# A change to a kernel

A Trainium2 kernel in Tile for eight cores. Each change is traced through the code before it is run; then its result is given, and at the end why.

## The inputs

From the reference program:

~~~python
kernel_name = 'mk_recurrent_d1_jaxref_r8_d59457'
~~~

The reference program's inputs, by name, type and shape, before any split over the cores:

~~~text
L0_attn_x: bfloat16 [4, 1024, 256]
L0_attn_l_q1: bfloat16 [8]
L0_attn_l_k1: bfloat16 [8]
L0_attn_l_q2: bfloat16 [8]
L0_attn_l_k2: bfloat16 [8]
L0_attn_wq: bfloat16 [512, 256]
L0_attn_wk: bfloat16 [512, 256]
L0_attn_wv: bfloat16 [256, 256]
L0_attn_wo: bfloat16 [256, 256]
L0_ffn_router_weight: bfloat16 [8, 256]
L0_ffn_router_bias: bfloat16 [8]
L0_ffn_gate_up_proj: bfloat16 [8, 256, 512]
L0_ffn_gate_up_proj_bias: bfloat16 [8, 512]
L0_ffn_down_proj: bfloat16 [8, 256, 256]
L0_ffn_down_proj_bias: bfloat16 [8, 256]
~~~

## The kernel

This version passes the check below. Lines that stand in the diff are not repeated here, as marked.

~~~python
import math
from contextlib import ExitStack
import ml_dtypes
import numpy as np
import concourse.bass as bass
import concourse.tile as tile
from concourse import mybir
from concourse.kernels.custom_comms.mesh import tile_mesh_allgather_device
BF = mybir.dt.bfloat16
F16 = mybir.dt.float16
F32 = mybir.dt.float32
I32 = mybir.dt.int32
ALU = mybir.AluOpType
AF = mybir.ActivationFunctionType
AX = mybir.AxisListType
L_INIT = 0.8 - 0.6 * math.exp(-0.3)
SCALE = 1.0 / math.sqrt(32.0)
T7 = math.tanh(0.851 * 7.0)
RSQRT_MAGIC = 0x5F3759DF
Y_LO, Y_HI = 1e-29, 1e32
def input_shard_spec():
    return {"L0_attn_x": (("core_a", "core_b"), None, None)}
def _consts():
    ident = np.eye(128, dtype=np.float32)
    tris, nats, natf = [], [], []
    for par in (0, 1):
        kg = np.arange(128)
        qg = 2 * np.arange(64) + par
        vis = kg[:, None] <= qg[None, :]
        tris.append(np.concatenate([vis, vis], 1).astype(np.float32))
        nats.append(np.concatenate([np.where(vis.T, 0.0, -1e30)] * 2, 0).astype(np.float32))
        vf = np.arange(256)[None, :] <= (2 * np.arange(128) + par)[:, None]
        natf.append(np.where(vf, 0.0, -1e30).astype(np.float32))
    return ident, np.stack(tris), np.stack(nats), np.stack(natf)
def _rsqrt(nc, pool, y, v, shape, tag, iters):
    a = pool.tile(shape, F32, name=f"{tag}_a", tag=f"{tag}_a")
    nc.vector.tensor_scalar(y.bitcast(I32), v.bitcast(I32), -0.5, float(RSQRT_MAGIC), ALU.mult, ALU.add)
    for _ in range(iters):
        nc.vector.scalar_tensor_tensor(a[:], y, -0.5, y, ALU.mult, ALU.mult)
        nc.vector.tensor_tensor(a[:], a[:], v, ALU.mult)
        nc.vector.scalar_tensor_tensor(y, a[:], 1.5, y, ALU.add, ALU.mult)
def kernel(tc, ins, outs):
    nc = tc.nc
    V, A, G, PE, SP = nc.vector, nc.scalar, nc.gpsimd, nc.tensor, nc.sync
    ident_np, tri_np, nat_np, natf_np = _consts()
    bf = ml_dtypes.bfloat16
    c_ident = nc.inline_tensor(ident_np.astype(bf), name="c_ident")
    c_tri = nc.inline_tensor(tri_np.astype(bf), name="c_tri")
    c_nat = nc.inline_tensor(nat_np.astype(bf), name="c_nat")
    c_natf = nc.inline_tensor(natf_np.astype(bf), name="c_natf")
    x_in = ins["L0_attn_x"]
    out = outs[0]
    with ExitStack() as es:
        cp = es.enter_context(tc.tile_pool(name="cp", bufs=1))
        wk = es.enter_context(tc.tile_pool(name="wk", bufs=2))
        ps_sc = es.enter_context(tc.tile_pool(name="ps_sc", bufs=2, space=bass.MemoryType.PSUM))
        ps_1 = es.enter_context(tc.tile_pool(name="ps_1", bufs=1, space=bass.MemoryType.PSUM))
        dp = es.enter_context(tc.tile_pool(name="dp", bufs=1, space=bass.MemoryType.DRAM))
        def sc_tile():
            return ps_sc.tile([128, 2, 512], F32, name="sc", tag="sc")
        junk = cp.tile([128, 512], BF, name="junk")
        V.memset(junk[:], 0.0)
        jk = cp.tile([128, 1], F32, name="jk")
        V.memset(jk[:], 1.0)
        eps = cp.tile([128, 1], F32, name="eps")
        V.memset(eps[:], 1e-5)
        A.activation(jk[:], jk[:], AF.Sqrt)
        def warm(n):
# ... lines 69 to 75 stand in the diff
            SP.dma_start(xs[:, 2 * i:2 * i + 2], xv[:, 2 * i:2 * i + 2])
        ident = cp.tile([128, 128], BF, name="ident")
        A.dma_start(ident[:], c_ident[:, :])
        wq_n = cp.tile([128, 4, 256], BF, name="wq_n")
        wk_n = cp.tile([128, 4, 256], BF, name="wk_n")
        wv_n = cp.tile([128, 2, 256], BF, name="wv_n")
        wo_n = cp.tile([128, 2, 256], BF, name="wo_n")
        A.dma_start(wq_n[:], ins["L0_attn_wq"].rearrange("(t p) d -> p t d", p=128))
        A.dma_start(wk_n[:], ins["L0_attn_wk"].rearrange("(t p) d -> p t d", p=128))
        A.dma_start(wv_n[:], ins["L0_attn_wv"].rearrange("(t p) d -> p t d", p=128))
        par = SP.partition_id() & 1
        parv = V.partition_id() & 1
        nat = cp.tile([128, 128], BF, name="nat")
        tri = cp.tile([128, 128], BF, name="tri")
        SP.dma_start(nat[:], c_nat[bass.ds(par, 1)].rearrange("o p c -> (o p) c"))
        SP.dma_start(tri[:], c_tri[bass.ds(par, 1)].rearrange("o p c -> (o p) c"))
        rw_n = cp.tile([8, 256], BF, name="rw_n")
        SP.dma_start(rw_n[:], ins["L0_ffn_router_weight"][:, :])
        rb = cp.tile([8, 1], BF, name="rb")
        SP.dma_start(rb[:], ins["L0_ffn_router_bias"][:].unsqueeze(1))
        gu_in, dn_in = ins["L0_ffn_gate_up_proj"], ins["L0_ffn_down_proj"]
        gw = cp.tile([128, 8, 2, 512], BF, name="gw", tag="big")
        gb = cp.tile([128, 8, 512], BF, name="gb")
        dw = cp.tile([128, 8, 2, 256], BF, name="dw")
        gwm = cp.tile([128, 8, 2, 512], F16, name="gwm")
        gub = cp.tile([8, 512], BF, name="gub")
        gu16 = cp.tile([8, 512], F16, name="gu16")
        SP.dma_start(gub[:], ins["L0_ffn_gate_up_proj_bias"][:, :])
        gud = dp.tile([8, 512], F16, name="gud")
        G.tensor_copy(gu16[:, 0:512:2], gub[:, 0:512:2])
        G.tensor_scalar(gu16[:, 1:512:2], gub[:, 1:512:2], 1.0, None, ALU.add)
        SP.dma_start(gud[:], gu16[:])
        for e0 in (0, 2, 4, 6):
            es_ = slice(e0, e0 + 2)
            SP.dma_start(gb[:, es_], gu_in[e0:e0 + 2, 127, :].unsqueeze(0).to_broadcast([128, 2, 512]))
            SP.dma_start(gw[:, es_], gu_in[e0:e0 + 2].rearrange("e (h p) c -> p e h c", p=128))
            if e0 == 0:
                SP.dma_start(gwm[127:128, :, 0, :], gud[:].unsqueeze(0))
            SP.dma_start(dw[:, es_], dn_in[e0:e0 + 2].rearrange("e (h p) c -> p e h c", p=128))
            if e0 == 0:
                dnb = cp.tile([8, 256], BF, name="dnb")
                SP.dma_start(dnb[:], ins["L0_ffn_down_proj_bias"][:, :])
                lv = cp.tile([128, 4, 8], BF, name="lv")
                for i, n in enumerate(["L0_attn_l_q1", "L0_attn_l_k1", "L0_attn_l_q2", "L0_attn_l_k2"]):
                    SP.dma_start(lv[:, i], ins[n][:].partition_broadcast(128))
            if e0 == 2:
                SP.dma_start(wo_n[:], ins["L0_attn_wo"].rearrange("(t p) d -> p t d", p=128))
        xo = cp.tile([128, 4, 256], BF, name="xo")
        SP.dma_start(xo[:], x_in[0].rearrange("(m p two) d -> two p m d", m=4, two=2)[bass.ds(par, 1)].rearrange("o p m d -> (o p) m d"))
        natf = cp.tile([128, 256], BF, name="natf")
        SP.dma_start(natf[:], c_natf[bass.ds(par, 1)].rearrange("o p c -> (o p) c"))
        id16 = cp.tile([128, 128], F16, name="id16")
        G.tensor_copy(id16[:], ident[:])
        P0 = cp.tile([128, 16, 256], BF, name="P0")
        vv = cp.tile([128, 8, 8, 33], F16, name="vv")
        G.memset(vv[:, :, :, 32:33], 1.0)
        onesc = cp.tile([128, 128], F32, name="onesc")
        G.memset(onesc[:], -1.6 * SCALE / (128.0 * 8.0))
# ... lines 134 to 151 stand in the diff
        ve = cp.tile([128, 8], F32, name="ve")
        xn = cp.tile([128, 8, 256], F16, name="xn")
        xnT = cp.tile([128, 2, 8, 128], F16, name="xnT")
        xoT = cp.tile([128, 2, 512], F16, name="xoT")
        xoM = cp.tile([128, 2, 512], F16, name="xoM")
# ... lines 157 to 230 stand in the diff
            pb = psb[:].bitcast(BF).rearrange("p a b -> p (a b)").rearrange("p (g c q) -> p g c q", g=16, c=2)
            for r in range(4):
                for u in range(2):
                    PE.transpose(pb[:, 2 * r + u].rearrange("p c q -> p (c q)"), pn[:, r, u, :], ident[:])
            for c in range(2):
                V.tensor_copy(P0[:, :, 128:192].rearrange("p (u c r) q -> p c r u q", u=2, c=2)[:, c], pb[:, 0:8, c, :].rearrange("p (r u) q -> p r u q", u=2))
        def moe_weights(e, eng):
            for h, n in ((0, 127), (1, 128)):
                eng.tensor_tensor(gwm[0:n, e, h], gw[0:n, e, h], gb[0:n, e], ALU.subtract)
        gate = cp.tile([128, 4, 256], F16, name="gate")
        W = cp.tile([128, 8, 512], F16, name="W")
        wT = cp.tile([8, 512], F16, name="wT")
        dnb2 = cp.tile([8, 256], BF, name="dnb2")
        rwT = cp.tile([128, 2, 8], F16, name="rwT")
        wd = dp.tile([8, 512], F16, name="wd")
        def router_weights():
            rwm = cp.tile([8, 256], F16, name="rwm")
            rwf = cp.tile([8, 1], F32, name="rwf")
            G.tensor_copy(rwf[:], rw_n[:, 127:128])
            G.tensor_scalar(rwm[:], rw_n[:], rwf[:], None, ALU.subtract)
            G.tensor_copy(rwm[:, 127:128], rb[:])
            psr = ps_1.tile([128, 512], F32, name="psU", tag="psU")
            prv = psr[:].bitcast(F16)
            for h in range(2):
# ... lines 255 to 292 stand in the diff
            for dst, off in ((G_, 0), (U_, 1)):
                for m in range(2):
                    cols = bass.ds(256 * m + off, 128, 2)
                    for h in range(2):
                        PE.matmul(dst[:, m, :], gwm[:, e, h, cols], xoM[:, h, 256 * c:256 * c + 256], start=h == 0, stop=h == 1)
            th = wk.tile([128, 2, 256], F16, name="th")
            A.activation(th[:], G_[:], AF.Tanh, scale=0.851)
            V.tensor_scalar(th[:], th[:], T7, 1.0, ALU.min, ALU.add)
            gl = wk.tile([128, 2, 256], F16, name="gl")
            V.scalar_tensor_tensor(gl[:], G_[:], 7.0, th[:], ALU.min, ALU.mult)
            uc = wk.tile([128, 2, 256], F16, name="uc")
            V.tensor_scalar(uc[:], U_[:], 8.0, -6.0, ALU.min, ALU.max)
            uw = wk.tile([128, 2, 256], F16, name="uw")
# ... lines 306 to 314 stand in the diff
            th = wk.tile([128, 2, 256], F32, name="sth")
# ... lines 316 to 328 stand in the diff
            Pr[m] = [cp.tile([128, 2, 256 * (m + 1)], BF, name=f"P{m}_{i}") for i in range(NR)]
            for tl in Pr[m]:
                G.memset(tl[:, :, 0:64], 0.0)
        cnt = {1: 0, 2: 0, 3: 0}
        def pair_scores(m, pr):
            t, r0 = pr // 2, 2 * (pr % 2)
            if m == 0:
                P = P0[:, 2 * pr:2 * pr + 2, :]
            else:
                P = Pr[m][cnt[m] % NR]
                cnt[m] += 1
                P = P[:]
            order = [2 * m + 1, 2 * m] + list(range(2 * m))
            nb = (len(order) + 3) // 4
            for b in range(nb):
                blk = order[4 * b:4 * b + 4]
                ps = sc_tile()
                for i, j in enumerate(blk):
                    for r2 in range(2):
                        r = r0 + r2
                        lo = 64 if (j == 2 * m + 1 or m == 0) else 0
                        PE.matmul(ps[:, r2, 128 * i + lo:128 * i + 128], kT[32 * r:32 * r + 32, t, 128 * j:128 * j + 128],
                                  qT[32 * r:32 * r + 32, t, 128 * m + lo:128 * m + 128], start=True, stop=True, tile_position=(32 * r, 0))
                if m == 0:
                    A.activation(P.rearrange("p r (b x) -> p r b x", b=2)[:, :, :, 64:128], ps[:, :, 0:256].rearrange("p r (b x) -> p r b x", b=2)[:, :, :, 64:128], AF.Exp, bias=cb[:], scale=SCALE)
                    V.tensor_tensor(P[:, :, 64:128], P[:, :, 64:128], tri[:, 0:64].unsqueeze(1).to_broadcast([128, 2, 64]), ALU.mult)
                else:
                    lo = 64 if b == 0 else 0
                    n = 128 * len(blk)
                    A.activation(P[:, :, 512 * b + lo:512 * b + n], ps[:, :, lo:n], AF.Exp, bias=cb[:], scale=SCALE)
                    if b == 0:
                        V.tensor_tensor(P[:, :, 64:192], P[:, :, 64:192], tri[:].unsqueeze(1).to_broadcast([128, 2, 128]), ALU.mult)
            return P, order
        def pair_av(av, P, order, pr):
            for r2 in range(2):
                hv = (2 * pr + r2) % 8
                for i, j in enumerate(order):
                    PE.matmul(av[:, hv, :], P[:, r2, 128 * i:128 * i + 128], vv[:, j, hv, :], start=i == 0, stop=i == len(order) - 1)
# ... lines 367 to 373 stand in the diff
            le = cp.tile([128, 2], F32, name="le")
            V.tensor_tensor(lp[:], lv[:, 0:4:2], lv[:, 1:4:2], ALU.mult)
# ... lines 376 to 382 stand in the diff
            V.reciprocal(rs[:], Y[:, m, half])
            if half == 0:
                om = wk.tile([128, 8, 32], F32, name="om")
                V.tensor_tensor(om[:], av[:, :, 0:32], rs[:].unsqueeze(2).to_broadcast([128, 8, 32]), ALU.mult)
            else:
                V.tensor_scalar(rs[:], rs[:], nlam[:], None, ALU.mult)
                o2 = wk.tile([128, 8, 32], F32, name="o2")
                V.tensor_tensor(o2[:], av[:, :, 0:32], rs[:].unsqueeze(2).to_broadcast([128, 8, 32]), ALU.mult)
                V.tensor_tensor(om[:], om[:], o2[:], ALU.add)
            return om
        def attn_out(m, om):
            sq = wk.tile([128, 64, 4], F32, name="sq")
            omf = om[:].rearrange("p h d -> p (h d)")
            G.tensor_tensor(sq[:].rearrange("p g k -> p (g k)"), omf, omf, ALU.mult)
            ms = wk.tile([128, 64], F32, name="ms")
            V.tensor_reduce(ms[:], sq[:], AX.X, ALU.add)
            V.tensor_scalar(ms[:], ms[:], 0.25, 1e-6, ALU.mult, ALU.add)
            rr = wk.tile([128, 64], F32, name="rr")
            _rsqrt(nc, wk, rr[:], ms[:], [128, 64], "rms", 2)
            on = wk.tile([128, 64, 4], F16, name="on")
            V.tensor_tensor(on[:], omf.rearrange("p (g k) -> p g k", k=4), rr[:].unsqueeze(2).to_broadcast([128, 64, 4]), ALU.mult)
            pst = ps_1.tile([128, 8, 33], F32, name="psA", tag="psA")
            ptv = pst[:].rearrange("p a b -> p (a b)").bitcast(F16)
            onf = on[:].rearrange("p g k -> p (g k)")
            for h in range(2):
                PE.transpose(ptv[:, 128 * h:128 * h + 128], onf[:, 128 * h:128 * h + 128], id16[:])
            oT = wk.tile([128, 2, 128], F16, name="oT")
            V.tensor_copy(oT[:].rearrange("p a b -> p (a b)"), ptv[:, 0:256])
# ... lines 411 to 429 stand in the diff
            for half in range(2):
                av = ps_1.tile([128, 8, 33], F32, name="psA", tag="psA")
                for hv in range(8):
                    g = 8 * half + hv
                    t, r = g // 4, g % 4
                    ps = sc_tile()
                    pf = ps[:].rearrange("p a b -> p (a b)")
                    for j in range(nb):
                        PE.matmul(pf[:, 128 * j:128 * j + 128], qT[32 * r:32 * r + 32, t, 128 * m:128 * m + 128],
                                  kT[32 * r:32 * r + 32, t, 128 * j:128 * j + 128], start=True, stop=True, tile_position=(32 * r, 0))
                    fs = sm[:].rearrange("p a b c -> p (a b c)")
                    if m:
                        V.tensor_copy(fs[:, 0:256 * m], pf[:, 0:256 * m])
                    V.tensor_tensor(fs[:, 256 * m:256 * m + 256], pf[:, 256 * m:256 * m + 256], natf[:], ALU.add)
                    fm = wk.tile([128, 1], F32, name="fm")
                    V.tensor_reduce(fm[:], fs[:, 0:128 * nb], AX.X, ALU.max)
                    V.tensor_scalar(fs[:, 0:128 * nb], fs[:, 0:128 * nb], fm[:], None, ALU.subtract)
                    fp = pn[:].rearrange("p a b c -> p (a b c)")
                    A.activation(fp[:, 0:128 * nb], fs[:, 0:128 * nb], AF.Exp, scale=SCALE)
                    pst = sc_tile()
                    ptb = pst[:].bitcast(BF).rearrange("p a b -> p (a b)")
                    for j in range(nb):
                        PE.transpose(ptb[:, 128 * j:128 * j + 128], fp[:, 128 * j:128 * j + 128], ident[:])
                    ft = Pr[3][0][:, 0, :]
                    V.tensor_copy(ft[:, 0:128 * nb], ptb[:, 0:128 * nb])
                    for j in range(nb):
                        PE.matmul(av[:, hv, :], ft[:, 128 * j:128 * j + 128], vv[:, j, hv, :], start=j == 0, stop=j == nb - 1)
                om = half_out(m, half, av, om)
            attn_out(m, om)
        send = cp.tile([128, 4, 256], BF, name="send")
        every = cp.tile([128, 4, 8, 256], BF, name="every", tag="big")
        ov = out.rearrange("b (m p two) d -> m p b two d", m=4, two=2)
        def finish(ms):
            ms_ = slice(ms[0], ms[-1] + 1)
            for m in ms:
                tmp = wk.tile([128, 256], F16, name="tmp")
                V.tensor_tensor(tmp[:], satt[:, m], gate[:, m], ALU.mult)
                V.tensor_tensor(send[:, m, :], tmp[:], xo[:, m, :], ALU.add)
            with tc.collective(replica_groups=[list(range(8))], shared_outs=[every[:, m] for m in ms], sems=len(ms)) as cc:
                for i, m in enumerate(ms):
                    cc.remote_dma_broadcast_einops(every[:, m], send[:, m], remote_sem=cc.sems[i], repeat="R p f -> S p R f")
                for i, m in enumerate(ms):
                    cc.wait_inc(cc.sems[i], 16, acquire=[every[:, m]])
            for m in ms:
                SP.dma_start(ov[m], every[:, m].rearrange("p (b two) d -> p b two d", two=2))
        def guard(ms):
            n = len(ms)
            ok = wk.tile([128, 16 * n], F32, name="ok")
            okn = wk.tile([128, 1], F32, name="okn")
            flag = wk.tile([1, 1], I32, name="flag")
            Yf = Y[:, ms[0]:ms[-1] + 1].rearrange("p m u h -> p (m u h)")
            V.tensor_scalar(ok[:], Yf, Y_LO, None, ALU.is_ge)
            V.scalar_tensor_tensor(ok[:], Yf, Y_HI, ok[:], ALU.is_le, ALU.mult)
            V.tensor_reduce(okn[:], ok[:], AX.X, ALU.add)
            psf = ps_1.tile([128, 8, 33], F32, name="psA", tag="psA")
            PE.matmul(psf[0:1, 0, 0:1], okn[:], ones[:, 0:1], start=True, stop=True)
            V.tensor_copy(flag[:], psf[0:1, 0, 0:1])
            cnt_ok = nc.values_load(flag[0:1, 0:1], min_val=0, max_val=2048 * n)
            with tc.If(cnt_ok < 2048 * n, preferred_fallthrough_block=False):
                for m in ms:
                    attn_tile_exact(m)
        moe = moe_gen()
        state = {"w": 0.0, "r": 0}
        def advance(w, per, off, top):
            state["w"] += w
# ... lines 495 to 528 stand in the diff
        finish((2, 3))
~~~

## The check

Each version is built for the chip and then run in the instruction-level simulator with its race detector on. The run must end, and the outputs must be finite and agree with the reference within bounds. A version can fail by a data race, a semaphore race, a deadlock, NaN or inf, wrong values, a read of memory that it has not written, or a refusal by the build. The simulator fills memory that was never written with NaN and refuses most reads of bytes that still belong to an earlier tile. Tile gives a tile its slot at its first write; tiles of one tag take their slots in the order in which the code first writes them, while other ready work may be reordered; a deadlock over slots is found when the kernel is built.

## Change 1, to the kernel above

~~~diff
--- before.py
+++ after.py
@@ -69,7 +69,6 @@
             ps = ps_1.tile([128, 512], F32, name="psA", tag="psA")
             for _ in range(n):
                 PE.matmul(ps[:], junk[:, 0:128], junk[:], start=True, stop=True)
-        warm(8)
         xv = x_in[0].rearrange("(j p) d -> p j d", p=128)
         xs = cp.tile([128, 8, 256], BF, name="xs")
         for i in range(4):
@@ -134,18 +133,16 @@
         ones = cp.tile([128, 128], F32, name="ones")
         G.memset(ones[:], 1.0)
         G.memset(P0[:, :, 0:64], 0.0)
-        def transpose_weight(src, nt, name, scale=None):
-            dst = cp.tile([128, 2, nt * 128], F16 if scale else BF, name=name)
-            for h in range(2):
-                ps = sc_tile()
-                pv = ps[:].bitcast(BF).rearrange("p a b -> p (a b)")
-                for t in range(nt):
-                    PE.transpose(pv[:, t * 128:(t + 1) * 128], src[:, t, h * 128:(h + 1) * 128], ident[:])
-                A.activation(dst[:, h, :], pv[:, 0:nt * 128], AF.Copy, scale=scale or 1.0)
-            return dst
-        wqT = transpose_weight(wq_n, 4, "wqT")
-        wkT = transpose_weight(wk_n, 4, "wkT")
-        wvT = transpose_weight(wv_n, 2, "wvT")
+        def weight_to_psum(src, nt, h):
+            ps = sc_tile()
+            pv = ps[:].bitcast(BF).rearrange("p a b -> p (a b)")
+            for t in range(nt):
+                PE.transpose(pv[:, t * 128:(t + 1) * 128], src[:, t, h * 128:(h + 1) * 128], ident[:])
+            return pv
+        wqT = cp.tile([128, 2, 512], BF, name="wqT")
+        wkT = cp.tile([128, 2, 512], BF, name="wkT")
+        wvT = cp.tile([128, 2, 256], BF, name="wvT")
+        woT = cp.tile([128, 2, 256], F16, name="woT")
         st = cp.tile([128, 8, 6], F32, name="st")
         mv = cp.tile([128, 8, 2], F32, name="mv")
         rstd = cp.tile([128, 8], F32, name="rstd")
@@ -157,74 +154,126 @@
         G.memset(xoM[96:128, 0, :], 1.0)
         kT = cp.tile([128, 4, 1024], F16, name="kT")
         qT = cp.tile([128, 4, 512], F16, name="qT")
-        def ln_half(half):
-            js = range(4 * half, 4 * half + 4)
-            sl = slice(4 * half, 4 * half + 4)
-            hs = slice(512 * half, 512 * half + 512)
-            os_ = slice(256 * half, 256 * half + 256)
+        def stats(*js):
             for j in js:
                 V.bn_stats(st[:, j], xs[:, j])
+        def aggr(*js):
             for j in js:
                 V.bn_aggr(mv[:, j], st[:, j])
+        def std(half):
+            sl = slice(4 * half, 4 * half + 4)
             A.activation(ve[:, sl], mv[:, sl, 1], AF.Sqrt, bias=eps[:])
-            V.reciprocal(rstd[:, sl], ve[:, sl])
+        def normalize(*js):
             for j in js:
                 V.tensor_scalar(xn[:, j], xs[:, j], mv[:, j, 0:1], rstd[:, j:j + 1], ALU.subtract, ALU.mult)
-            ps = sc_tile()
+        def xn_to_psum(half, ps):
             pv = ps[:].bitcast(F16).rearrange("p a b -> p (a b)").rearrange("p (h c) -> p h c", h=2)
-            for h in range(2):
-                for jj, j in enumerate(js):
-                    PE.transpose(pv[:, h, jj * 128:(jj + 1) * 128], xn[:, j, h * 128:(h + 1) * 128], id16[:])
-                V.tensor_copy(xoT[:, h, os_], pv[:, h, bass.ds(parv, 256, 2)])
-                A.copy(xnT[:, h, sl, :], pv[:, h, 0:512].rearrange("p (j c) -> p j c", j=4))
-        def proj_half(half):
-            hs = slice(512 * half, 512 * half + 512)
-            os_ = slice(256 * half, 256 * half + 256)
-            psq = [ps_1.tile([128, 2, 256], F32, name=n, tag=n) for n in ("psG", "psU")]
-            for t in (0, 2, 1, 3):
+            for jj in range(4):
                 for h in range(2):
-                    PE.matmul(psq[t % 2][:, t // 2, :], wqT[:, h, t * 128:(t + 1) * 128], xoT[:, h, os_], start=h == 0, stop=h == 1)
+                    PE.transpose(pv[:, h, jj * 128:(jj + 1) * 128], xn[:, 4 * half + jj, h * 128:(h + 1) * 128], id16[:])
+            return pv
+        def one_bank(n):
+            return ps_1.tile([128, 2, 256], F32, name=n, tag=n)
+        mx = cp.tile([128, 4, 2], F32, name="mx")
+        mxs = cp.tile([128, 1], F32, name="mxs")
+        sm = cp.tile([128, 4, 2, 128], F32, name="sm")
+        pn = cp.tile([128, 4, 2, 128], BF, name="pn")
+        cb = cp.tile([128, 1], F32, name="cb")
+        ET = mybir.EngineType
+        with tc.manual_schedule(engines={ET.PE, ET.Activation, ET.DVE}):
+            warm(8)
+            stats(0, 1, 2, 3)
+            aggr(0, 1, 2, 3)
+            std(0)
+            pwq = [weight_to_psum(wq_n, 4, h) for h in range(2)]
+            for h in range(2):
+                A.copy(wqT[:, h, :], pwq[h][:, 0:512])
+            stats(4)
+            V.reciprocal(rstd[:, 0:4], ve[:, 0:4])
+            normalize(0, 1, 2, 3)
+            warm(2)
+            pwk = [weight_to_psum(wk_n, 4, h) for h in range(2)]
+            for h in range(2):
+                A.copy(wkT[:, h, :], pwk[h][:, 0:512])
+            stats(5, 6)
+            pv = xn_to_psum(0, one_bank("psY"))
+            pwv = [weight_to_psum(wv_n, 2, h) for h in range(2)]
+            for h in range(2):
+                V.tensor_copy(xoT[:, h, 0:256], pv[:, h, bass.ds(parv, 256, 2)])
+                A.copy(xnT[:, h, 0:4, :], pv[:, h, 0:512].rearrange("p (j c) -> p j c", j=4))
+            stats(7)
+            aggr(4, 5, 6, 7)
+            std(1)
+            for h in range(2):
+                A.copy(wvT[:, h, :], pwv[h][:, 0:256])
+            A.activation(jk[:], jk[:], AF.Exp)
+            psq = [one_bank(n) for n in ("psG", "psU")]
+            for i in range(2):
+                for t in (i, i + 2):
+                    for h in range(2):
+                        PE.matmul(psq[i][:, t // 2, :], wqT[:, h, t * 128:(t + 1) * 128], xoT[:, h, 0:256], start=h == 0, stop=h == 1)
+            V.reciprocal(rstd[:, 4:8], ve[:, 4:8])
+            normalize(4, 5)
+            psk = []
             for i in range(2):
                 ps = sc_tile()
+                psk.append(ps)
                 for t2 in range(2):
                     t = i + 2 * t2
                     for h in range(2):
-                        PE.matmul(ps[:, t2, :], wkT[:, h, t * 128:(t + 1) * 128], xnT[:, h, 4 * half:4 * half + 4, :], start=h == 0, stop=h == 1)
-                V.tensor_copy(qT[:, i::2, os_], psq[i][:])
-                A.copy(kT[:, i::2, hs], ps[:])
-        def proj_v(half):
-            ps = sc_tile()
+                        PE.matmul(ps[:, t2, :], wkT[:, h, t * 128:(t + 1) * 128], xnT[:, h, 0:4, :], start=h == 0, stop=h == 1)
+                V.tensor_copy(qT[:, i::2, 0:256], psq[i][:])
+            A.copy(kT[:, 0::2, 0:512], psk[0][:])
+            V.tensor_copy(kT[:, 1::2, 0:128], psk[1][:, :, 0:128])
+            A.copy(kT[:, 1::2, 128:512], psk[1][:, :, 128:512])
+            pse = []
+            for r in range(4):
+                n = ("psA", "psY", "psG", "psU")[r]
+                ps = one_bank(n)
+                pse.append(ps)
+                PE.matmul(ps[:, 0], ident[:], nat[:].unsqueeze(1).to_broadcast([128, 2, 128]), start=True, stop=False)
+            for u in range(2):
+                for c in range(2):
+                    t = 2 * u + c
+                    for r in range(4):
+                        PE.matmul(pse[r][64 * c:64 * c + 64, 0, 128 * u:128 * u + 128], qT[32 * r:32 * r + 32, t, 0:64], kT[32 * r:32 * r + 32, t, 0:128], start=False, stop=u == 1, tile_position=(32 * r, 64 * c))
+            psv = sc_tile()
             for jj in range(4):
                 for h in range(2):
-                    PE.matmul(ps[:, jj // 2, 256 * (jj % 2):256 * (jj % 2) + 256], xnT[:, h, 4 * half + jj, :], wvT[:, h, :], start=h == 0, stop=h == 1)
-            A.copy(vv[:, 4 * half:4 * half + 4, :, 0:32], ps[:].rearrange("p b (u h d) -> p (b u) h d", u=2, h=8))
-        warm(12)
-        ln_half(0)
-        proj_half(0)
-        mx = cp.tile([128, 4, 2], F32, name="mx")
-        sm = cp.tile([128, 4, 2, 128], F32, name="sm")
-        pn = cp.tile([128, 4, 2, 128], BF, name="pn")
-        cb = cp.tile([128, 1], F32, name="cb")
-        pse = []
-        for r in range(4):
-            n = ("psG", "psU", "psA", "psY")[r]
-            ps = ps_1.tile([128, 2, 128], F32, name=n, tag=n)
-            pse.append(ps)
-            PE.matmul(ps[:], ident[:], nat[:].unsqueeze(1).to_broadcast([128, 2, 128]), start=True, stop=False)
-        for u in range(2):
-            for c in range(2):
-                t = 2 * u + c
-                for r in range(4):
-                    PE.matmul(pse[r][64 * c:64 * c + 64, u, :], qT[32 * r:32 * r + 32, t, 0:64], kT[32 * r:32 * r + 32, t, 0:128], start=False, stop=u == 1, tile_position=(32 * r, 64 * c))
-        for r in range(4):
-            V.tensor_reduce(mx[:, r], pse[r][:], AX.X, ALU.max)
-        mxs = cp.tile([128, 1], F32, name="mxs")
-        V.tensor_reduce(mxs[:], mx[:], AX.XY, ALU.add)
-        for r in range(4):
-            V.tensor_tensor(sm[:, r], pse[r][:], mx[:, r].unsqueeze(2).to_broadcast([128, 2, 128]), ALU.subtract)
-        psc = ps_1.tile([128, 512], F32, name="psG", tag="psG")
-        PE.matmul(psc[:, 0:1], onesc[:], mxs[:], start=True, stop=True)
-        V.tensor_copy(cb[:], psc[:, 0:1])
+                    PE.matmul(psv[:, jj // 2, 256 * (jj % 2):256 * (jj % 2) + 256], xnT[:, h, jj, :], wvT[:, h, :], start=h == 0, stop=h == 1)
+            A.copy(vv[:, 0:4, :, 0:32], psv[:].rearrange("p b (u h d) -> p (b u) h d", u=2, h=8))
+            for r in range(4):
+                V.tensor_reduce(mx[:, r], pse[r][:, 0].rearrange("p (u k) -> p u k", u=2), AX.X, ALU.max)
+            V.tensor_reduce(mxs[:], mx[:], AX.XY, ALU.add)
+            V.tensor_tensor(sm[:, 0], pse[0][:, 0].rearrange("p (u k) -> p u k", u=2), mx[:, 0].unsqueeze(2).to_broadcast([128, 2, 128]), ALU.subtract)
+        def cb_and_rest():
+            PE.matmul(pse[0][:, 1, 0:1], onesc[:], mxs[:], start=True, stop=True)
+            V.tensor_copy(cb[:], pse[0][:, 1, 0:1])
+            for r in range(1, 4):
+                V.tensor_tensor(sm[:, r], pse[r][:, 0].rearrange("p (u k) -> p u k", u=2), mx[:, r].unsqueeze(2).to_broadcast([128, 2, 128]), ALU.subtract)
+        def half1_x():
+            normalize(6, 7)
+            pv = xn_to_psum(1, one_bank("psY"))
+            for h in range(2):
+                V.tensor_copy(xoT[:, h, 256:512], pv[:, h, bass.ds(parv, 256, 2)])
+                A.copy(xnT[:, h, 4:8, :], pv[:, h, 0:512].rearrange("p (j c) -> p j c", j=4))
+        def half1_k(t):
+            ps = ps_1.tile([128, 512], F32, name="psG", tag=("psG", "psU")[t % 2])
+            for h in range(2):
+                PE.matmul(ps[:], wkT[:, h, t * 128:(t + 1) * 128], xnT[:, h, 4:8, :], start=h == 0, stop=h == 1)
+            A.copy(kT[:, t, 512:1024], ps[:])
+        def half1_q(i):
+            ps = one_bank("psY")
+            for t in (i, i + 2):
+                for h in range(2):
+                    PE.matmul(ps[:, t // 2, :], wqT[:, h, t * 128:(t + 1) * 128], xoT[:, h, 256:512], start=h == 0, stop=h == 1)
+            V.tensor_copy(qT[:, i::2, 256:512], ps[:])
+        def half1_v(i):
+            ps = one_bank("psY")
+            for jj in range(2):
+                for h in range(2):
+                    PE.matmul(ps[:, jj, :], xnT[:, h, 4 + 2 * i + jj, :], wvT[:, h, :], start=h == 0, stop=h == 1)
+            A.copy(vv[:, 4 + 2 * i:6 + 2 * i, :, 0:32], ps[:].rearrange("p u (h d) -> p u h d", h=8))
         def first_rows():
             A.activation(pn[:], sm[:], AF.Exp, scale=SCALE)
             psb = sc_tile()
@@ -255,38 +304,40 @@
                 PE.transpose(prv[:, 8 * h:8 * h + 8], rwm[:, h * 128:(h + 1) * 128], id16[0:8, 0:8])
             V.tensor_copy(rwT[:], prv[:, 0:16].rearrange("p (h e) -> p h e", h=2))
             V.tensor_scalar(dnb2[:], dnb[:], 2.0, None, ALU.mult)
-        def router(half):
-            os_ = slice(256 * half, 256 * half + 256)
-            G.tensor_copy(xoM[0:127, 0, os_], xoT[0:127, 0, os_])
-            G.tensor_copy(xoM[:, 1, os_], xoT[:, 1, os_])
+        def router():
+            for half in range(2):
+                os_ = slice(256 * half, 256 * half + 256)
+                G.tensor_copy(xoM[0:127, 0, os_], xoT[0:127, 0, os_])
+                G.tensor_copy(xoM[:, 1, os_], xoT[:, 1, os_])
             psr = ps_1.tile([128, 512], F32, name="psU", tag="psU")
-            for m in range(2):
+            for m in range(4):
                 for h in range(2):
-                    PE.matmul(psr[:, 8 * m:8 * m + 8], xoM[:, h, 256 * half + 128 * m:256 * half + 128 * m + 128], rwT[:, h, :], start=h == 0, stop=h == 1)
-            lg = wk.tile([128, 2, 8], F32, name="lg")
-            V.tensor_copy(lg[:], psr[:, 0:16].rearrange("p (m e) -> p m e", m=2))
-            t8 = wk.tile([128, 2, 8], F32, name="t8")
-            for m in range(2):
+                    PE.matmul(psr[:, 8 * m:8 * m + 8], xoM[:, h, 128 * m:128 * m + 128], rwT[:, h, :], start=h == 0, stop=h == 1)
+            lg = cp.tile([128, 4, 8], F32, name="lg")
+            V.tensor_copy(lg[:], psr[:, 0:32].rearrange("p (m e) -> p m e", m=4))
+            t8 = cp.tile([128, 4, 8], F32, name="t8")
+            for m in range(4):
                 V.max(t8[:, m], lg[:, m])
-            wgt = wk.tile([128, 2, 8], F32, name="wgt")
-            msk = wk.tile([128, 2, 8], F32, name="msk")
-            V.tensor_tensor(wgt[:], lg[:], t8[:, :, 0:1].to_broadcast([128, 2, 8]), ALU.subtract)
-            V.tensor_tensor(msk[:], lg[:], t8[:, :, 1:2].to_broadcast([128, 2, 8]), ALU.is_ge)
+            wgt = cp.tile([128, 4, 8], F32, name="wgt")
+            msk = cp.tile([128, 4, 8], F32, name="msk")
+            V.tensor_tensor(wgt[:], lg[:], t8[:, :, 0:1].to_broadcast([128, 4, 8]), ALU.subtract)
+            V.tensor_tensor(msk[:], lg[:], t8[:, :, 1:2].to_broadcast([128, 4, 8]), ALU.is_ge)
             A.activation(wgt[:], wgt[:], AF.Exp)
             V.tensor_tensor(wgt[:], wgt[:], msk[:], ALU.mult)
-            wsum = wk.tile([128, 2], F32, name="wsum")
+            wsum = cp.tile([128, 4], F32, name="wsum")
             V.tensor_reduce(wsum[:], wgt[:], AX.X, ALU.add)
             V.tensor_scalar(wsum[:], wsum[:], 2.0, None, ALU.mult)
             V.reciprocal(wsum[:], wsum[:])
-            wg16 = wk.tile([128, 2, 8], F16, name="wg16")
-            V.tensor_tensor(wg16[:], wgt[:], wsum[:].unsqueeze(2).to_broadcast([128, 2, 8]), ALU.mult)
+            wg16 = cp.tile([128, 4, 8], F16, name="wg16")
+            V.tensor_tensor(wg16[:], wgt[:], wsum[:].unsqueeze(2).to_broadcast([128, 4, 8]), ALU.mult)
             psr = ps_1.tile([128, 512], F32, name="psU", tag="psU")
             prv = psr[:].bitcast(F16)
-            for m in range(2):
+            for m in range(4):
                 PE.transpose(prv[0:8, m * 128:(m + 1) * 128], wg16[:, m], id16[:])
-            V.tensor_copy(wT[:, os_], prv[0:8, 0:256])
-            SP.dma_start(wd[:, os_], wT[:, os_])
-            SP.dma_start(W[:, :, os_], wd[:, os_].unsqueeze(0).to_broadcast([128, 8, 256]))
+            V.tensor_copy(wT[:], prv[0:8, 0:512])
+            SP.dma_start(wd[:], wT[:])
+            SP.dma_start(W[:, :, 0:256], wd[:, 0:256].unsqueeze(0).to_broadcast([128, 8, 256]))
+            SP.dma_start(W[:, :, 256:512], wd[:, 256:512].unsqueeze(0).to_broadcast([128, 8, 256]))
         def moe_round(c, e, psy):
             G_ = ps_1.tile([128, 2, 256], F32, name="psG", tag="psG")
             U_ = ps_1.tile([128, 2, 256], F32, name="psU", tag="psU")
@@ -306,9 +357,10 @@
             G.tensor_tensor(uw[:], uc[:], W[:, e, 256 * c:256 * c + 256].unsqueeze(1).to_broadcast([128, 2, 256]), ALU.mult)
             ac = wk.tile([128, 2, 256], F16, name="ac")
             V.tensor_tensor(ac[:], uw[:], gl[:], ALU.mult)
+            yield
             for tt in range(2):
                 for m in range(2):
-                    PE.matmul(psy[:, tt, :], ac[:, m, 128 * tt:128 * tt + 128], dw[:, e, m, :], start=(e == 0 and m == 0 and tt == 0), stop=False)
+                    PE.matmul(psy[c][:, tt, :], ac[:, m, 128 * tt:128 * tt + 128], dw[:, e, m, :], start=(e == 0 and m == 0 and tt == 0), stop=False)
         def moe_end(c, psy):
             for tt in range(2):
                 PE.matmul(psy[:, tt, :], wT[:, 256 * c + 128 * tt:256 * c + 128 * tt + 128], dnb2[:], start=False, stop=tt == 1)
@@ -316,13 +368,28 @@
             A.activation(th[:], psy[:], AF.Tanh, scale=0.5)
             V.scalar_tensor_tensor(gate[:, 2 * c:2 * c + 2], th[:], 1.0, psy[:], ALU.add, ALU.mult)
         def moe_gen():
+            back = None
+            psy = {}
             for c in (0, 1):
-                psy = ps_1.tile([128, 2, 256], F32, name="psY", tag="psY")
                 for e in range(8):
-                    moe_round(c, e, psy)
-                    if e == 7:
-                        moe_end(c, psy)
+                    if e == 0:
+                        psy[c] = None
+                    fr = moe_round(c, e, psy)
+                    next(fr)
+                    if back:
+                        moe_back(back, psy)
+                    back = (c, e, fr)
+                    if (c, e) == (1, 7):
+                        moe_back(back, psy)
                     yield
+        def moe_back(back, psy):
+            c, e, fr = back
+            if e == 0:
+                psy[c] = ps_1.tile([128, 2, 256], F32, name="psY", tag="psY")
+            for _ in fr:
+                pass
+            if e == 7:
+                moe_end(c, psy[c])
         NR = 4
         Pr = {}
         for m in (1, 2, 3):
@@ -367,7 +434,6 @@
         satt = cp.tile([128, 4, 256], F16, name="satt")
         Y = cp.tile([128, 4, 2, 8], F32, name="Y")
         nlam = cp.tile([128, 1], F32, name="nlam")
-        late = {}
         def lam():
             lp = cp.tile([128, 2, 8], F32, name="lp")
             ls = cp.tile([128, 2], F32, name="ls")
@@ -376,7 +442,12 @@
             V.tensor_reduce(ls[:], lp[:], AX.X, ALU.add)
             A.activation(le[:], ls[:], AF.Exp)
             V.tensor_scalar(nlam[:], le[:, 1:2], le[:, 0:1], -L_INIT, ALU.subtract, ALU.add)
-            late["woT"] = transpose_weight(wo_n, 2, "woT", scale=0.5 * (1.0 - L_INIT))
+            for h in range(2):
+                ps = one_bank("psY")
+                pv = ps[:].bitcast(BF).rearrange("p a b -> p (a b)")
+                for t in range(2):
+                    PE.transpose(pv[:, t * 128:(t + 1) * 128], wo_n[:, t, h * 128:(h + 1) * 128], ident[:])
+                A.activation(woT[:, h, :], pv[:, 0:256], AF.Copy, scale=0.5 * (1.0 - L_INIT))
         def half_out(m, half, av, om):
             V.tensor_copy(Y[:, m, half], av[:, :, 32])
             rs = wk.tile([128, 8], F32, name="rs")
@@ -411,19 +482,28 @@
             pss = ps_1.tile([128, 8, 33], F32, name="psA", tag="psA")
             psv = pss[:].rearrange("p a b -> p (a b)")[:, 0:256]
             for h in range(2):
-                PE.matmul(psv, oT[:, h, :], late["woT"][:, h, :], start=h == 0, stop=h == 1)
+                PE.matmul(psv, oT[:, h, :], woT[:, h, :], start=h == 0, stop=h == 1)
             V.tensor_copy(satt[:, m, :], psv)
-        def attn_tile(m):
-            om = None
-            for half in range(2):
-                av = ps_1.tile([128, 8, 33], F32, name="psA", tag="psA")
-                for pp in range(4):
-                    pr = 4 * half + pp
+        def attn_gen():
+            back = []
+            av = om = None
+            units = [(m, pr) for m in (1, 0, 2, 3) for pr in range(8)]
+            for n in range(len(units) + 1):
+                if n < len(units):
+                    m, pr = units[n]
                     P, order = pair_scores(m, pr)
+                    back.append((m, pr, P, order))
+                if n:
+                    m, pr, P, order = back.pop(0)
+                    if pr % 4 == 0:
+                        av = ps_1.tile([128, 8, 33], F32, name="psA", tag="psA")
                     pair_av(av, P, order, pr)
-                    yield
-                om = half_out(m, half, av, om)
-            attn_out(m, om)
+                    if pr % 4 == 3:
+                        om = half_out(m, pr // 4, av, om)
+                    if pr == 7:
+                        attn_out(m, om)
+                if n < len(units):
+                    yield units[n]
         def attn_tile_exact(m):
             om = None
             nb = 2 * m + 2
@@ -495,34 +575,25 @@
             while state["r"] < top and state["w"] >= state["r"] * per + off:
                 next(moe)
                 state["r"] += 1
-        proj_v(0)
-        router_weights()
-        router(0)
-        first_rows()
+        sched = {
+            (1, 0): [cb_and_rest],
+            (1, 1): [half1_x],
+            (1, 2): [router_weights, router],
+            (1, 3): [lambda: [half1_k(t) for t in range(4)]],
+            (1, 4): [lambda: [half1_q(i) for i in range(2)]],
+            (1, 5): [lambda: [half1_v(i) for i in range(2)], first_rows],
+            (1, 6): [lam],
+            (2, 4): [lambda: guard((0, 1)), lambda: finish((0, 1))],
+        }
         for e in range(8):
             moe_weights(e, G)
-        ln_half(1)
-        for m in (1, 0):
-            for i, _ in enumerate(attn_tile(m)):
-                if m == 1 and i == 1:
-                    proj_half(1)
-                if m == 1 and i == 2:
-                    proj_v(1)
-                if m == 1 and i == 3:
-                    lam()
-                if m == 1 and i == 5:
-                    router(1)
-                advance(2 * m + 3, 7.5, 10, 8)
-        while state["r"] < 8:
-            next(moe)
-            state["r"] += 1
-        guard((0, 1))
-        state["w"] = 0
-        for m in (2, 3):
-            for i, _ in enumerate(attn_tile(m)):
-                advance(2 * m + 3, 14.0, 14.0 * -8 + 8, 14)
-                if m == 2 and i == 0:
-                    finish((0, 1))
+        for m, pr in attn_gen():
+            for f in sched.get((m, pr), ()):
+                f()
+            if m == 1 and pr >= 4 or m == 0:
+                advance(1.0, 1.4, 0, 8)
+            elif m >= 2:
+                advance(1.0, 2.0, -4, 14)
         guard((2, 3))
         for _ in moe:
             pass
~~~

### Trace

1. Hunks in order.
 - (a) The early `warm(8)` is removed.
 - (b) `transpose_weight` becomes `weight_to_psum` on tag `sc`, with `wqT`, `wkT`, `wvT`, `woT` allocated in `cp`.
 - (c) `ln_half`, `proj_half` and `proj_v` become a `tc.manual_schedule` block on PE, ACT and DVE plus the functions `cb_and_rest`, `half1_x`, `half1_k`, `half1_q`, `half1_v`. These use tags `psA`, `psY`, `psG`, `psU`, `sc`; the write of `cb` moves into `cb_and_rest`.
 - (d) `router` handles all four tiles at once.
 - (e) `moe_round` gains a `yield`; `moe_gen` and `moe_back` run the down matmuls one round late, on `psY`.
 - (f) `lam` writes `woT` through `psY`.
 - (g) `attn_tile` becomes `attn_gen`, with scores one unit ahead of `pair_av`.
 - (h) The main loop takes its side work from `sched`.

2. Banks and slots in the manual block. `ps_sc` holds 2 slots of two banks and `ps_1` holds four one-bank tags, so 8 banks, as many as exist. The `sc` order is `pwq` x2, `pwk` x2, `pwv` x2, `psk` x2, `psv`. Could a fixed order lock? PE runs wq transposes, `warm(2)`, then wk transposes, which wait for `A.copy(wqT...)`. ACT reaches those copies after `std(0)`, which needs `aggr(0, 1, 2, 3)`. DVE reaches `normalize` after `std(0)` and the reciprocal. The wv transposes need the wkT copies, which stand earlier on ACT. `psk` needs the `wvT` copies; those follow `std(1)`, which follows `aggr(4, 5, 6, 7)` on DVE, itself after the `xoT` copies, whose transposes are earlier on PE. `psv` needs psk[0] released by `A.copy(kT[:, 0::2, 0:512], psk[0][:])`, which precedes everything ACT does for `psv`. No cycle appears.

3. `psY` in that block: `pv` is read by V (`xoT`) and A (`xnT`) in one bank. The PSUM page makes two engines in one bank × quadrant an error at the same moment; Tile's bank tracker serializes same-bank pairs on two engines within a tensor, so this pair is ordered.

4. `pse` accumulation. The identity matmul has `start=True` over `ps[:, 0]`, 256 columns; the score matmuls add with `start=False` into columns 128u..128u+127, partitions 64c..64c+63. Each r has its own bank, so row tiles r do not share one. Later, `PE.matmul(pse[0][:, 1, 0:1], onesc[:], mxs[:], start=True, stop=True)` clears the written bits of the psA bank. The Trainium skill's PSUM page says such a matmul clears bits and not data, and the r=0 group has already been read by the reduce and by the `sm[:, 0]` subtract. Nothing is lost there.

5. Who writes `cb`, and before which read? The tile is declared by `cb = cp.tile([128, 1], F32, name="cb")`. Its only printed writer is `V.tensor_copy(cb[:], pse[0][:, 1, 0:1])`, in `cb_and_rest`, and no memset of it is printed. `cb_and_rest` is called only through `(1, 0): [cb_and_rest]`. The reader is `pair_scores`: `A.activation(P[:, :, 512 * b + lo:512 * b + n], ps[:, :, lo:n], AF.Exp, bias=cb[:], scale=SCALE)`.

6. The main loop by hand. `for m, pr in attn_gen():` starts the generator.
 - n = 0: `units[0]` is (1, 0), so `P, order = pair_scores(m, pr)` executes in full. Order is [3, 2, 0, 1], nb = 1, one `sc` tile, matmuls over j = 3, 2, 0, 1, then the Exp with `bias=cb[:]`, lo = 64, n = 512. `if n:` is false. Then `yield units[n]` hands (1, 0) out.
 - Only now does the body run `sched.get((1, 0))`, that is, `cb_and_rest`, and `cb` gets its first write.
 - n = 1: `pair_scores(1, 1)` reads `cb` after that write.

 So the Exp of unit (1, 0) is traced before any write to `cb`. Could reordering save it? Tile takes RAW and WAR from the access history in code order: the Exp comes first, so the later write is ordered after the read, not before. The read has no earlier producer, and `cb` does not even hold a slot at that point, as the slot comes with the first write. In the old code the `cb` copy stood before any `attn_tile`; that order is gone.

7. Consequence of step 6: four bytes per partition that nobody wrote are read as the Exp's bias. The simulator fills unwritten memory with NaN; carried on, P for heads 0 and 1 of tile m=1 would become NaN and reach `av`. The unwritten read comes ahead of any NaN result.

8. Remaining places. `psY` in `lam` at (1, 6): at (1, 4) w=1 gives round e0's front; at (1, 5) w=2 >= 1.4 gives e1 and the back of e0, opening `psy[0]`. `lam`'s `psY` tiles therefore wait for `moe_end(0)`, while `woT` is needed by `attn_out(1)`. Does the MoE need anything of attention? Its tags are `psG`, `psU`, `psY` and its own `wk` tags, and it never reads `woT`. So MoE work can proceed first. Must it be traced before the `tc.If` of `guard((0, 1))`? By (0, 7), w=12 and r=8; at (2, 0), w=13 >= 8*2-4 = 12 runs round (1, 0) and with it the back of (0, 7) and `moe_end(0)`. The guard stands at (2, 4), later. That closes without a cycle.

9. Half 1 data: `half1_x` at (1, 1) precedes `router` at (1, 2) and `half1_k/q/v` at (1, 3) to (1, 5). Of kT, qT and vv the m=1 units need only kT columns 0..511, qT 128..255 and vv tiles 0..3, all written by the end of the manual block. m=0 reads `P0` after `first_rows` at (1, 5). `sm[:, 1:4]` is written at (1, 0), before `first_rows`. `woT` is written at (1, 6), before `attn_out(1)` at n=8. `W` and `wT` are written at (1, 2), before the first `advance` at (1, 4). These close by code order.

10. `guard((0, 1))` at (2, 4): pair (2, 3) has been popped and `half_out` traced, so the half-0 `av` has its last reader before `psf` takes `psA`. `attn_out(0)` ran at n=16. `Y` for m=0 and 1 is complete.

11. Weighing. The one certain fault is `bias=cb[:]` in unit (1, 0), traced one yield ahead of the only write of `cb`; it holds on every schedule. NaN would be its later effect; a complaint from the builder about the slotless tile is a lesser possibility, since the printed lines do not show how it treats such a read. The forecast is a read of memory never written.

Verdict before the run: it reads memory that it has not written, or goes out of bounds (chance of passing: 4 in 100).

### Result

The version deadlocked.

~~~text
concourse.bass_interp.DeadlockException: Deadlock detected!
Tile om_1423 (needed by I-1306, BassTileConditionalBlock from kernel.py::568) is waiting for a slot of tag 'om' (without tag= or offset=, a tile's tag is its name) of pool 'wk' (bufs=2); only 1 of that tag's slots is held (by om_1281), but this control-flow block can't start until as many are free as its body uses.
If the tiles on a line above must be live at the same time, raise bufs= for their tag or give some of them another tag.
Core 0, ins I-1946, InstTensorTensor from kernel.py::546 deadlocked waiting for instruction I-1569, InstTensorCopy from kernel.py::486 to complete in instruction I-1946
Core 0, ins I-1947, InstTensorTensor from kernel.py::547 deadlocked waiting for instruction I-1946, InstTensorTensor from kernel.py::546 to complete in instruction I-1947
Core 0, ins I-1949, InstTensorTensor from kernel.py::546 deadlocked waiting for instruction I-1944, InstTensorCopy from kernel.py::486 to complete in instruction I-1949
Core 0, ins I-1949, InstTensorTensor from kernel.py::546 deadlocked waiting for instruction I-1946, InstTensorTensor from kernel.py::546 to start in instruction I-1949
Core 0, ins I-1950, InstTensorTensor from kernel.py::547 deadlocked waiting for instruction I-1949, InstTensorTensor from kernel.py::546 to complete in instruction I-1950
Core 0, ins I-1954, InstRemoteDMABroadcastHostgenTriggerAnt from kernel.py::550 deadlocked waiting for instruction I-1947, InstTensorTensor from kernel.py::547 to complete in instruction I-1954
Core 0, ins I-1955, InstRemoteDMABroadcastHostgenTriggerAnt from kernel.py::550 deadlocked waiting for instruction I-1950, InstTensorTensor from kernel.py::547 to complete in instruction I-1955
Core 0, ins I-1955, InstRemoteDMABroadcastHostgenTriggerAnt from kernel.py::550 deadlocked waiting for instruction I-1954, InstRemoteDMABroadcastHostgenTriggerAnt from kernel.py::550 to start in instruction I-1955
[cut]
~~~

## Trying a fix

The conditional block of `guard((0, 1))` needs slots of tag `om` (bufs=2), and `om_1281` holds one. Its body runs `attn_tile_exact` for m=0 and m=1, whose `half_out` each writes one `om`, so it wants both slots. The new entry `(2, 4)` runs the guard after n=20 has popped (2, 3): `half_out(2, 0)` has written an `om` whose readers, `half_out(2, 1)` and `attn_out(2)`, are traced after the block. Formerly the guard preceded tile 2. The exact tiles need their own slots. Moving the guard to (2, 1) to (2, 3) would meet an open `av` on `psA`. Step 6 also holds: `cb` needs its write before the generator starts. The message is cut.

~~~diff
--- before.py
+++ after.py
@@ -449,10 +449,10 @@
                     PE.transpose(pv[:, t * 128:(t + 1) * 128], wo_n[:, t, h * 128:(h + 1) * 128], ident[:])
                 A.activation(woT[:, h, :], pv[:, 0:256], AF.Copy, scale=0.5 * (1.0 - L_INIT))
-        def half_out(m, half, av, om):
+        def half_out(m, half, av, om, tag="om"):
             V.tensor_copy(Y[:, m, half], av[:, :, 32])
             rs = wk.tile([128, 8], F32, name="rs")
             V.reciprocal(rs[:], Y[:, m, half])
             if half == 0:
-                om = wk.tile([128, 8, 32], F32, name="om")
+                om = wk.tile([128, 8, 32], F32, name=tag, tag=tag)
                 V.tensor_tensor(om[:], av[:, :, 0:32], rs[:].unsqueeze(2).to_broadcast([128, 8, 32]), ALU.mult)
             else:
@@ -535,5 +535,5 @@
                     for j in range(nb):
                         PE.matmul(av[:, hv, :], ft[:, 128 * j:128 * j + 128], vv[:, j, hv, :], start=j == 0, stop=j == nb - 1)
-                om = half_out(m, half, av, om)
+                om = half_out(m, half, av, om, "omx")
             attn_out(m, om)
         send = cp.tile([128, 4, 256], BF, name="send")
@@ -577,5 +577,4 @@
                 state["r"] += 1
         sched = {
-            (1, 0): [cb_and_rest],
             (1, 1): [half1_x],
             (1, 2): [router_weights, router],
@@ -588,4 +587,5 @@
         for e in range(8):
             moe_weights(e, G)
+        cb_and_rest()
         for m, pr in attn_gen():
             for f in sched.get((m, pr), ()):
~~~

With tag `omx` the block finds two free slots whatever tile 2 holds, and no other `wk` or PSUM tag of its body is live across it: the half-0 `av` has been read out. `cb` is written before the first Exp reads it. The new tag costs 2 x 1 KiB per partition, which the printed tiles appear to leave room for. The remaining risks are a space refusal and a race or wrong value that the deadlock hid; these weigh less than the two cures. Chance of passing: 77 in 100.

The patched version passed the check.

The pass confirms `omx` and the earlier `cb_and_rest()` together, neither hunk alone; the patched version was not run on a chip. The `omx` slots cure the fault, adding no order. Given up is the tracing of unit (1, 0)'s scores ahead of `cb_and_rest`. Older than the change and still to mend: if the arm of `guard((0, 1))` is taken, the copy into `ft = Pr[3][0][:, 0, :]` overwrites the zeroed columns 0 to 63, which tile 3 needs.

## Why change 1 failed

The rule is Tile's: an `If` is scheduled as one unit, so it starts only when every tag has as many free slots as its body uses for the tiles that are first written in it. A held slot counts against it until the tile's last access has run. Here that access could not run first: the `om` of tile 2 is read last in `attn_out(2)`, after `half_out` for half 1, whose `av` takes the `psA` slot only after the block's own `psA` tiles, since tiles of one tag are first written in code order. So the block and that reader each waited for the other.

The kernel before the change called `guard((0, 1))` after the loop over m=1 and 0 and before the one over m=2 and 3, where no `om` was live.

For `cb` the rule is that an access depends only on those traced before it. A generator runs its code up to the `yield` before the loop body gets its turn. The old `cb` copy stood ahead of every `attn_tile`.

On a chip. The build stops while the instructions are being ordered, so no program exists and nothing reaches a chip.

The trace in hindsight. Step 10 fell short: its statements are true, but it wrote "pair (2, 3) has been popped and `half_out` traced" and, as to slots, checked only that `av` frees `psA`. It did not ask what `half_out` leaves alive: `om`, kept across the yield. No step counted the `wk` tags used inside `tc.If`. The printed code showed bufs=2, one `om` per `attn_tile_exact`, two tiles in `ms`, and `units` placing n=20 midway through m=2.

Steps 5 and 6 hold: the Exp of (1, 0) is traced before the only write of `cb`. The patched version does not have that second fault; what it alone would report was not run. Step 11 called it the one certain fault and forecast its report, which was wrong: the slot deadlock was there too, and it stops the build before any read is simulated. The `psY` count of step 8 holds when recounted.

To carry over. When a `tc.If` block is moved to a point where tiles are live, such as a yield of a software-pipelined generator, list every tile alive there that the block's body does not use and whose last access cannot run before the block, and check, tag by tag, that bufs minus the slots they hold covers the slots that the block's body uses.
